# A change to a kernel

A Trainium2 kernel in Tile. Each change is traced through the code before it is run; then its result is given, and at the end why.

## The inputs

From the reference program:

~~~python
kernel_name = 'mk_conv_preact_d2_conv_nchw384_25aa02'
def setup_inputs(seed: int = 0):
    np.random.seed(seed)
    _w = jnp.asarray
    def _rec_inputs():
        import jax
        import jax.numpy as jnp
        _gk = jax.random.key(seed)
        x = -0.0001538 + 1 * jax.random.normal(jax.random.fold_in(_gk, 1), (4, 384, 64, 64), jnp.float32)
        return x
    x = _rec_inputs()
    def _L0_conv_setup():
        import jax, jax.numpy as jnp
        import numpy as np
        DIM = 384
        D_STATE = 16
        D_CONV = 4
        EXPAND = 2
        D_INNER = EXPAND * DIM
        DT_RANK = DIM // 16
        B_SZ, H_SP, W_SP = (4, 64, 64)
        def _silu(v):
            return v * jax.nn.sigmoid(v)
        key = jax.random.key(seed)
        ks = jax.random.split(key, 12)
        s = lambda k, shape, scale: jax.random.normal(k, shape, dtype=jnp.float32) * scale
        x = jax.random.normal(ks[0], (B_SZ, DIM, H_SP, W_SP), dtype=jnp.float32)
        inputs = {'x': x, 'ln_w': jnp.ones((DIM,), jnp.float32), 'ln_b': jnp.zeros((DIM,), jnp.float32), 'in_proj_w': s(ks[1], (2 * D_INNER, DIM), DIM ** (-0.5)), 'conv_w': s(ks[2], (D_INNER, 1, D_CONV), D_CONV ** (-0.5)), 'conv_b': s(ks[3], (D_INNER,), 0.02), 'x_proj_w': s(ks[4], (DT_RANK + 2 * D_STATE, D_INNER), D_INNER ** (-0.5)), 'dt_w': s(ks[5], (D_INNER, DT_RANK), DT_RANK ** (-0.5)), 'dt_b': s(ks[6], (D_INNER,), 0.5) - 4.0, 'A_log': jnp.log(jnp.broadcast_to(jnp.arange(1, D_STATE + 1, dtype=jnp.float32), (D_INNER, D_STATE))), 'D': jnp.ones((D_INNER,), jnp.float32), 'out_proj_w': s(ks[7], (DIM, D_INNER), D_INNER ** (-0.5))}
        return inputs
    _L0_conv_all = _L0_conv_setup()
    _L0_conv_in = {k: v for k, v in _L0_conv_all.items() if k in ('ln_w', 'ln_b', 'in_proj_w', 'conv_w', 'conv_b', 'x_proj_w', 'dt_w', 'dt_b', 'A_log', 'D', 'out_proj_w', )}
    del _L0_conv_all
    def _L1_conv_setup():
        import jax, jax.numpy as jnp
        import numpy as np
        K, P, S, HEADS = (3, 1, 2, 12)
        key = jax.random.key(seed)
        ks = jax.random.split(key, 6)
        B, C, H, W = (8, 384, 64, 64)
        k4h = K ** 4 * HEADS
        return {'x': jax.random.normal(ks[0], (B, C, H, W), jnp.float32), 'attn_w': jax.random.normal(ks[1], (k4h, C), jnp.float32) * 0.02, 'attn_b': jnp.zeros((k4h,), jnp.float32), 'conv_w': jax.random.normal(ks[2], (K * K * C, C), jnp.float32) * np.sqrt(2.0 / (K * K * C)), 'proj_w': jax.random.normal(ks[3], (C, C), jnp.float32) * 0.02, 'proj_b': jnp.zeros((C,), jnp.float32)}
    _L1_conv_all = _L1_conv_setup()
    _L1_conv_in = {k: v for k, v in _L1_conv_all.items() if k in ('attn_w', 'attn_b', 'conv_w', 'proj_w', 'proj_b', )}
    del _L1_conv_all
    return {
        "x": x,
        "L0_conv_ln_w": _L0_conv_in["ln_w"],
        "L0_conv_ln_b": _L0_conv_in["ln_b"],
        "L0_conv_in_proj_w": _L0_conv_in["in_proj_w"],
        "L0_conv_conv_w": _L0_conv_in["conv_w"],
        "L0_conv_conv_b": _L0_conv_in["conv_b"],
        "L0_conv_x_proj_w": _L0_conv_in["x_proj_w"],
        "L0_conv_dt_w": _L0_conv_in["dt_w"],
        "L0_conv_dt_b": _L0_conv_in["dt_b"],
        "L0_conv_A_log": _L0_conv_in["A_log"],
        "L0_conv_D": _L0_conv_in["D"],
        "L0_conv_out_proj_w": _L0_conv_in["out_proj_w"],
        "L1_conv_attn_w": _L1_conv_in["attn_w"],
        "L1_conv_attn_b": _L1_conv_in["attn_b"],
        "L1_conv_conv_w": _L1_conv_in["conv_w"],
        "L1_conv_proj_w": _L1_conv_in["proj_w"],
        "L1_conv_proj_b": _L1_conv_in["proj_b"],
    }
~~~

## The kernel

This version passes the check below. Parts that the changes do not touch are left out, as marked.

~~~python
import concourse.bass as bass
import concourse.tile as tile
from concourse import mybir
from concourse._compat import with_exitstack
F32 = mybir.dt.float32
AF = mybir.ActivationFunctionType
ALU = mybir.AluOpType
AX = mybir.AxisListType
P = 128
C = 384
NCB = C // P
DI = 768
NJ = DI // P
NS = 16
RK = 24
KC = 4
TM = 241
CG = 32
NQ = DI // CG
NG = NS // 4
# ... lines 21 to 81 stand in the diff
    lnb = load("lnb", [P, NCB])
    win = load("win", [P, NCB, 2 * DI])
    cw = load("cw", [P, NJ, KC])
# ... lines 85 to 93 stand in the diff
    wout = load("wout", [P, NJ, NCB, P])
    cdiag = wp.tile([P, NJ, KC, P], F32, tag="cdiag", name="cdiag")
# ... lines 96 to 324 stand in the diff
    B, _, H, W = out.shape
    NR = 4
    NW = W // 2
    NT = H // (2 * NR)
    ROWS = 2 * NR + 1
    NA = HEADS * KK * KK
    NH = NA // 2
    scale = float(HD) ** -0.5
    _, ident, _, _ = consts
    wp = ctx.enter_context(tc.tile_pool(name="wp1", bufs=1))
    io = ctx.enter_context(tc.tile_pool(name="io1", bufs=2))
    act = ctx.enter_context(tc.tile_pool(name="act1", bufs=2))
    pa = ctx.enter_context(tc.tile_pool(name="pa", bufs=1, space=bass.MemoryType.PSUM))
    pv = ctx.enter_context(tc.tile_pool(name="pv", bufs=2, space=bass.MemoryType.PSUM))
    pt = ctx.enter_context(tc.tile_pool(name="pt", bufs=2, space=bass.MemoryType.PSUM))
    po = ctx.enter_context(tc.tile_pool(name="po", bufs=2, space=bass.MemoryType.PSUM))
    def load(name, shape):
        t = wp.tile(shape, F32, tag=name, name=name)
        nc.sync.dma_start(t, w[name])
        return t
    wa = load("wa", [P, NCB, NA])
    ab = load("ab", [1, NA])
    wv = load("wv", [P, NCB, KK, C])
    wpr = load("wpr", [P, NCB, NCB, P])
    pb = load("pb", [P, NCB])
    ones = wp.tile([1, P], F32, tag="ones", name="ones")
    nc.gpsimd.memset(ones, 1.0)
    nc.vector.tensor_scalar_mul(wa, wa, 0.25)
    carry = None
    for b in range(B):
        for t in range(NT):
            first, last = t == 0, t == NT - 1
            lo = 1 if first else 0
            xr = io.tile([P, NCB, ROWS, W], F32, tag="xr", name="xr")
            for cb in range(NCB):
                nc.sync.dma_start(
                    xr[:, cb, lo:, :],
                    x1[b, :, (2 * NR * t + lo - 1) * W : (2 * NR * t + ROWS - 1) * W].rearrange(
                        "(p cb) (r w) -> p cb r w", cb=NCB, w=W
                    )[:, cb],
                )
            xp = act.tile([P, 3, NCB, ROWS, NW], F32, tag="xp", name="xp")
            nc.gpsimd.memset(xp[:, 0, :, :, 0:1], 0.0)
            if first:
                nc.gpsimd.memset(xp[:, :, :, 0, :], 0.0)
            for kj in range(3):
                j0 = 1 if kj == 0 else 0
                w0 = 2 * j0 + kj - 1
                for odd in range(2):
                    r0 = 1 if odd else 2 * lo
                    i0 = NR + 1 if odd else lo
                    i1 = ROWS if odd else NR + 1
                    nc.scalar.activation(
                        xp[:, kj, :, i0:i1, j0:],
                        xr[:, :, r0:ROWS:2, w0 : W - 2 + kj : 2],
                        AF.Identity,
                        bias=bi1[:, b : b + 1],
                        scale=sc1[:, b : b + 1],
                    )
            xf = xp.rearrange("p kj cb r w -> p kj cb (r w)")
            def pixel(q):
                ki, kj = divmod(q, 3)
                row = (0, NR + 1, 1)[ki]
                return xf[:, kj, :, row * NW : (row + NR) * NW]
            t2 = act.tile([P, NCB, NR * NW], F32, tag="t2", name="t2")
            t3 = act.tile([P, NCB, NR * NW], F32, tag="t3", name="t3")
            nc.vector.tensor_add(t2, pixel(4), pixel(5))
            nc.vector.tensor_add(t3, pixel(7), pixel(8))
            nc.vector.tensor_add(t2, t2, t3)
            psa = pa.tile([P, 2, 512], F32, tag="psa", name="psa")
            for h in range(2):
                nc.tensor.matmul(
                    psa[:, h, :NH], ones, ab[:, h * NH : (h + 1) * NH], start=True, stop=False
                )
                for cb in range(NCB):
                    nc.tensor.matmul(
                        psa[:, h, :NH],
                        t2[:, cb, :],
                        wa[:, cb, h * NH : (h + 1) * NH],
                        start=False,
                        stop=(cb == NCB - 1),
                    )
            at = act.tile([P, 2, NH // KK, KK], F32, tag="at", name="at")
            mx = act.tile([P, 2, NH // KK], F32, tag="mx", name="mx")
            for h in range(2):
                logits = psa[:, h, :NH].rearrange("p (a q) -> p a q", q=KK)
                nc.vector.reduce_max(mx[:, h, :], logits, AX.X)
                nc.vector.tensor_sub(
                    at[:, h], logits, mx[:, h, :].unsqueeze(2).to_broadcast([P, NH // KK, KK])
                )
            nc.scalar.activation(at, at, AF.Exp, scale=scale)
            rs = act.tile([P, 2, NH // KK], F32, tag="rs", name="rs1")
            nc.vector.reduce_sum(rs, at, AX.X)
            nc.vector.reciprocal(rs, rs)
            nc.vector.tensor_mul(at, at, rs.unsqueeze(3).to_broadcast([P, 2, NH // KK, KK]))
            a4 = at.rearrange("p h a q -> p (h a q)").rearrange("p (n o q) -> p n o q", n=HEADS, q=KK)
            acc = act.tile([P, KK, C], F32, tag="acc", name="acc")
            for q in range(KK):
                pix = pixel(q)
                psv = pv.tile([P, C], F32, tag="psv", name="psv")
# ... lines 425 to 432 left out
                prod = acc if q == 0 else act.tile([P, KK, C], F32, tag="prod", name="prod", bufs=3)
                nc.vector.tensor_mul(
                    prod.rearrange("p o (n d) -> p n o d", d=HD),
                    a4[:, :, :, q : q + 1].to_broadcast([P, HEADS, KK, HD]),
                    psv.rearrange("p (n d) -> p n d", d=HD).unsqueeze(2).to_broadcast([P, HEADS, KK, HD]),
# ... lines 438 to 442 left out
            if first:
# ... lines 444 to 447 left out
            for o in range(KK):
                ki, kj = divmod(o, 3)
                pst = pt.tile([P, NCB, P], F32, tag="pst", name="pst")
                for cb in range(NCB):
                    nc.tensor.transpose(pst[:, cb, :], acc[:, o, cb * P : (cb + 1) * P], ident)
                dst = fold[:, :, ki : ki + 2 * NR - 1 : 2, kj : kj + W - 1 : 2]
                nc.vector.tensor_add(dst, dst, pst.rearrange("p cb (r w) -> p cb r w", w=NW))
            carry = fold
            ot = io.tile([P, NCB, ROWS, W], F32, tag="ot", name="ot")
            spans = [(lo, 2 * NR)] + ([(2 * NR, ROWS)] if last else [])
            for r0, r1 in spans:
                n = (r1 - r0) * W
                for cb in range(NCB):
                    pso = po.tile([P, 512], F32, tag="pso", name="pso")
                    for cc in range(NCB):
                        nc.tensor.matmul(
                            pso[:, :n],
                            wpr[:, cc, cb, :],
                            fold[:, cc, r0:r1, 1 : W + 1],
                            start=(cc == 0),
                            stop=(cc == NCB - 1),
                        )
                    nc.vector.scalar_tensor_tensor(
                        ot[:, cb, r0:r1, :],
                        pso[:, :n].rearrange("p (r w) -> p r w", w=W),
                        pb[:, cb : cb + 1],
                        xr[:, cb, r0:r1, :],
                        ALU.add,
                        ALU.add,
                    )
            hi = spans[-1][1]
            y0 = 2 * NR * t - 1
            for cb in range(NCB):
                nc.sync.dma_start(
                    out[b].rearrange("(p cb) h w -> p cb h w", cb=NCB)[:, cb, y0 + lo : y0 + hi, :],
                    ot[:, cb, lo:hi, :],
                )
@with_exitstack
def layers(ctx, tc, w, out):
    nc = tc.nc
    x = w["x"]
    B, _, H, W = x.shape
    dram = ctx.enter_context(tc.tile_pool(name="dram", bufs=1, space=bass.MemoryType.DRAM))
    cp = ctx.enter_context(tc.tile_pool(name="cp", bufs=1))
    x1 = dram.tile([B, C, H * W], F32, tag="x1", name="x1")
    blk12 = cp.tile([P, P], F32, tag="blk12", name="blk12")
    nc.sync.dma_start(blk12, w["blk12"])
    ident = cp.tile([P, P], F32, tag="ident", name="ident")
    nc.sync.dma_start(ident, w["ident"])
    eps = cp.tile([P, 1], F32, tag="eps", name="eps")
    nc.gpsimd.memset(eps, 1e-5)
    one = cp.tile([P, 1], F32, tag="one", name="one")
    nc.gpsimd.memset(one, 1.0)
    sc1 = cp.tile([P, B], F32, tag="sc1", name="sc1")
    bi1 = cp.tile([P, B], F32, tag="bi1", name="bi1")
    consts = (blk12, ident, eps, one)
    mamba_layer(tc, x.rearrange("b c h w -> b c (h w)"), w, x1, sc1, bi1, consts)
    outlook_layer(tc, x1, w, out, sc1, bi1, consts)
def layouts(inputs):
    import numpy as np
    g = {k: np.asarray(v) for k, v in inputs.items()}
    c = np.ascontiguousarray
    def inner(v):
        v = v.reshape(NJ, P, *v.shape[1:])
        return c(np.swapaxes(v, 0, 1))
    a = {}
    a["x"] = c(g["x"])
    a["lnw"] = c(g["L0_conv_ln_w"].reshape(P, NCB))
    a["lnb"] = c(g["L0_conv_ln_b"].reshape(P, NCB))
    a["win"] = c(g["L0_conv_in_proj_w"].T.reshape(P, NCB, 2 * DI))
    a["cw"] = inner(g["L0_conv_conv_w"].reshape(DI, KC))
    a["cbias"] = inner(g["L0_conv_conv_b"])
    wx = g["L0_conv_x_proj_w"]
    a["wx"] = inner(np.concatenate([wx[RK:], wx[:RK]], 0).T)
    a["wdt"] = c(g["L0_conv_dt_w"].T)
    a["dtb"] = inner(g["L0_conv_dt_b"])
    a["alog"] = c(
        g["L0_conv_A_log"].reshape(NQ, CG, NG, 4).transpose(3, 1, 0, 2).reshape(P, NQ, NG)
    )
    a["dvec"] = inner(g["L0_conv_D"])
    a["wout"] = c(inner(g["L0_conv_out_proj_w"].T).reshape(P, NJ, P, NCB).transpose(0, 1, 3, 2))
    a["wa"] = c(g["L1_conv_attn_w"].T.reshape(P, NCB, -1))
    a["ab"] = c(g["L1_conv_attn_b"].reshape(1, -1))
    a["wv"] = c(g["L1_conv_conv_w"].reshape(KK, C, C).transpose(2, 0, 1).reshape(P, NCB, KK, C))
    wpr = g["L1_conv_proj_w"].T.reshape(NCB, P, P, NCB)
    a["wpr"] = c(wpr.transpose(1, 0, 3, 2))
    a["pb"] = c(g["L1_conv_proj_b"].reshape(P, NCB))
    f = np.float32
    a["ident"] = np.eye(P, dtype=f)
    a["avg"] = np.full((P, P), 1.0 / C, f)
# ... lines 538 to 546 stand in the diff
    import concourse.bacc as bacc
    from concourse.bass_utils import run_bass_kernel_spmd
    arrays = {f"in_{k}": v for k, v in layouts(inputs).items()}
    nc = bacc.Bacc("TRN2", target_bir_lowering=False, num_devices=1)
    w = {
        k[3:]: nc.dram_tensor(k, v.shape, F32, kind="ExternalInput").ap() for k, v in arrays.items()
    }
    out = nc.dram_tensor("out", arrays["in_x"].shape, F32, kind="ExternalOutput").ap()
    with tile.TileContext(nc) as tc:
        layers(tc, w, out)
    r = run_bass_kernel_spmd(nc, [arrays], core_ids=[0])
    return r.results[0]["out"]
~~~

## The check

Each version is built for the chip and then run in the instruction-level simulator with its race detector on. The run must end, and the outputs must be finite and agree with the reference within bounds. A version can fail by a data race, a semaphore race, a deadlock, NaN or inf, wrong values, a read of memory that it has not written, or a refusal by the build. The simulator fills memory that was never written with NaN and refuses most reads of bytes that still belong to an earlier tile. Tile gives a tile its slot at its first write; tiles of one tag take their slots in the order in which the code first writes them, while other ready work may be reordered; a deadlock over slots is found when the kernel is built.

## Change 1, to the kernel above

~~~diff
--- before.py
+++ after.py
@@ -21,61 +21,82 @@
 HEADS = 12
 HD = C // HEADS
 KK = 9
-def group_norm_coeffs(nc, small, psum, blk12, eps, mv, sc, bi):
+class InOrder:
+    def __init__(self, tc, engine):
+        self.tc = tc
+        self.engine = engine
+    def __getattr__(self, name):
+        issue = getattr(self.engine, name)
+        def call(*args, **kwargs):
+            return self.tc.keep_in_program_order(issue(*args, **kwargs))
+        return call
+def group_norm_coeffs(pe, ve, gp, small, psum, blk12, mhalf, mv, sc, bi):
     pm = psum.tile([P, 2, TM], F32, tag="mm", name="pm")
     for cb in range(NCB):
-        nc.tensor.matmul(pm[:, 0, 0:1], blk12, mv[:, cb, 0:1], start=(cb == 0), stop=(cb == NCB - 1))
+        pe.matmul(pm[:, 0, 0:1], blk12, mv[:, cb, 0:1], start=(cb == 0), stop=(cb == NCB - 1))
     mg = small.tile([P, 1], F32, tag="mg", name="mg")
-    nc.vector.tensor_copy(mg, pm[:, 0, 0:1])
+    ve.tensor_copy(mg, pm[:, 0, 0:1])
     dev = small.tile([P, NCB], F32, tag="dev", name="dev")
-    nc.vector.tensor_scalar(dev, mv[:, :, 0], mg, None, ALU.subtract)
-    nc.vector.tensor_mul(dev, dev, dev)
-    nc.vector.tensor_add(dev, dev, mv[:, :, 1])
+    ve.tensor_scalar(dev, mv[:, :, 0], mg, None, ALU.subtract)
+    ve.tensor_mul(dev, dev, dev)
+    ve.tensor_add(dev, dev, mv[:, :, 1])
     pv = psum.tile([P, 2, TM], F32, tag="mm", name="pv")
     for cb in range(NCB):
-        nc.tensor.matmul(pv[:, 0, 0:1], blk12, dev[:, cb : cb + 1], start=(cb == 0), stop=(cb == NCB - 1))
-    sd = small.tile([P, 1], F32, tag="sd", name="sd")
-    nc.scalar.activation(sd, pv[:, 0, 0:1], AF.Sqrt, bias=eps)
-    nc.vector.reciprocal(sc, sd)
-    nc.vector.scalar_tensor_tensor(bi, mg, -1.0, sc, ALU.mult, ALU.mult)
+        pe.matmul(pv[:, 0, 0:1], blk12, dev[:, cb : cb + 1], start=(cb == 0), stop=(cb == NCB - 1))
+    ve.tensor_scalar_add(sc, pv[:, 0, 0:1], 1e-5)
+    gp.tensor_tensor(sc, sc, mhalf, ALU.pow)
+    ve.scalar_tensor_tensor(bi, mg, -1.0, sc, ALU.mult, ALU.mult)
 @with_exitstack
 def mamba_layer(ctx, tc, x, w, x1, sc1, bi1, consts):
     nc = tc.nc
     B, _, L = x.shape
     blk12, ident, eps, one = consts
+    pe, ve, ae, gp, sp = (
+        InOrder(tc, e) for e in (nc.tensor, nc.vector, nc.scalar, nc.gpsimd, nc.sync)
+    )
     wp = ctx.enter_context(tc.tile_pool(name="wp", bufs=1))
     small = ctx.enter_context(tc.tile_pool(name="small", bufs=2))
-    io = ctx.enter_context(tc.tile_pool(name="io", bufs=4))
+    io = ctx.enter_context(tc.tile_pool(name="io", bufs=3))
     front = ctx.enter_context(tc.tile_pool(name="front", bufs=1))
     cross = ctx.enter_context(tc.tile_pool(name="cross", bufs=2))
     rep = ctx.enter_context(tc.tile_pool(name="rep", bufs=3))
     scan = ctx.enter_context(tc.tile_pool(name="scan", bufs=5))
     dram = ctx.enter_context(tc.tile_pool(name="dscr", bufs=3, space=bass.MemoryType.DRAM))
     pmm = ctx.enter_context(tc.tile_pool(name="pmm", bufs=2, space=bass.MemoryType.PSUM))
-    prx = ctx.enter_context(tc.tile_pool(name="prx", bufs=1, space=bass.MemoryType.PSUM))
+    pbb = ctx.enter_context(tc.tile_pool(name="pbb", bufs=1, space=bass.MemoryType.PSUM))
     pda = ctx.enter_context(tc.tile_pool(name="pda", bufs=1, space=bass.MemoryType.PSUM))
     py = ctx.enter_context(tc.tile_pool(name="py", bufs=1, space=bass.MemoryType.PSUM))
-    def load(name, shape, engine=nc.sync):
+    def load(name, shape):
         t = wp.tile(shape, F32, tag=name, name=name)
-        engine.dma_start(t, w[name])
+        sp.dma_start(t, w[name])
         return t
+    mhalf = wp.tile([P, 1], F32, tag="mhalf", name="mhalf")
+    gp.memset(mhalf, -0.5)
+    XT = 256
+    NX = L // XT
     coeffs = {}
-    XT = 256
-    def x_stats(b):
-        st = small.tile([P, NCB, L // XT, 6], F32, tag="xst", name="xst", bufs=1)
-        for i in range(L // XT):
-            xs = io.tile([P, NCB, XT], F32, tag="xt", name="xs")
-            nc.sync.dma_start(xs, x[b, :, i * XT : (i + 1) * XT].rearrange("(p cb) l -> p cb l", cb=NCB))
-            for cb in range(NCB):
-                nc.vector.bn_stats(st[:, cb, i, :], xs[:, cb, :])
+    xstats = {}
+    def x_load(b, i):
+        if i == 0:
+            xstats[b] = small.tile([P, NCB, NX, 6], F32, tag="xst", name="xst", bufs=1)
+        xs = io.tile([P, NCB, XT], F32, tag="xt", name="xs")
+        sp.dma_start(xs, x[b, :, i * XT : (i + 1) * XT].rearrange("(p cb) l -> p cb l", cb=NCB))
+        return xs
+    def x_stat(b, i, xs):
+        st = xstats[b]
+        for cb in range(NCB):
+            ve.bn_stats(st[:, cb, i, :], xs[:, cb, :])
+    def x_coeffs(b):
         mv = small.tile([P, NCB, 2], F32, tag="mv", name="mv")
         for cb in range(NCB):
-            nc.vector.bn_aggr(mv[:, cb, :], st[:, cb].rearrange("p a s -> p (a s)"))
+            ve.bn_aggr(mv[:, cb, :], xstats[b][:, cb].rearrange("p a s -> p (a s)"))
         sc = small.tile([P, 1], F32, tag="sc0", name="sc0")
         bi = small.tile([P, 1], F32, tag="bi0", name="bi0")
-        group_norm_coeffs(nc, small, pmm, blk12, eps, mv, sc, bi)
+        group_norm_coeffs(pe, ve, gp, small, pmm, blk12, mhalf, mv, sc, bi)
         coeffs[b] = (sc, bi)
-    x_stats(0)
+    for i in range(NX):
+        x_stat(0, i, x_load(0, i))
+    x_coeffs(0)
     avg = load("avg", [P, P])
     onesc = load("onesc", [P, 1])
     lnw = load("lnw", [P, NCB])
@@ -85,9 +106,8 @@
     cbias = load("cbias", [P, NJ])
     wx = load("wx", [P, NJ, 2 * NS + RK])
     wdt = wp.tile([2 * NS + RK, DI], F32, tag="wdt", name="wdt")
-    nc.sync.dma_start(wdt[2 * NS :, :], w["wdt"])
+    sp.dma_start(wdt[2 * NS :, :], w["wdt"])
     dtb = load("dtb", [P, NJ])
-    erep = load("erep", [P, 4, P])
     ssum = load("ssum", [P, CG])
     alog = load("alog", [P, NQ, NG])
     dvec = load("dvec", [P, NJ])
@@ -96,229 +116,369 @@
     ddiag = wp.tile([P, NJ, P], F32, tag="ddiag", name="ddiag")
     for j in range(NJ):
         for k in range(KC):
-            nc.gpsimd.tensor_scalar(cdiag[:, j, k, :], ident, cw[:, j, k : k + 1], None, ALU.mult)
-        nc.gpsimd.tensor_scalar(ddiag[:, j, :], ident, dvec[:, j : j + 1], None, ALU.mult)
+            gp.tensor_scalar(cdiag[:, j, k, :], ident, cw[:, j, k : k + 1], None, ALU.mult)
+        gp.tensor_scalar(ddiag[:, j, :], ident, dvec[:, j : j + 1], None, ALU.mult)
     aneg = wp.tile([P, NQ, NG], F32, tag="aneg", name="aneg")
-    nc.scalar.activation(aneg, alog, AF.Exp)
-    nc.vector.tensor_scalar_mul(aneg, aneg, -1.0)
-    mhalf = wp.tile([P, 1], F32, tag="mhalf", name="mhalf")
-    nc.gpsimd.memset(mhalf, -0.5)
+    ae.activation(aneg, alog, AF.Exp)
+    ve.tensor_scalar_mul(aneg, aneg, -1.0)
+    chunks = [(b, ci, t0, min(TM, L - t0)) for b in range(B) for ci, t0 in enumerate(range(0, L, TM))]
+    NC = -(-L // TM)
+    NU = NQ // 2
     halo = {}
-    def front_part(b, t0, t):
-        sc, bi = coeffs[b]
-        xt = io.tile([P, NCB, XT], F32, tag="xt", name="xt")
-        nc.sync.dma_start(xt[:, :, :t], x[b, :, t0 : t0 + t].rearrange("(p cb) l -> p cb l", cb=NCB))
-        u = front.tile([P, NCB, TM], F32, tag="u", name="u")
-        nc.scalar.activation(u[:, :, :t], xt[:, :, :t], AF.Identity, bias=bi, scale=sc)
-        ps = pmm.tile([P, 2, TM], F32, tag="mm", name="ps_ln")
+    class Chunk:
+        pass
+    live = {}
+    def f_load(c):
+        c.xt = io.tile([P, NCB, XT], F32, tag="xt", name="xt")
+        sp.dma_start(
+            c.xt[:, :, : c.t], x[c.b, :, c.t0 : c.t0 + c.t].rearrange("(p cb) l -> p cb l", cb=NCB)
+        )
+    def f_norm(c):
+        t = c.t
+        sc, bi = coeffs[c.b]
+        c.u = u = front.tile([P, NCB, TM], F32, tag="u", name="u", bufs=2)
+        ae.activation(u[:, :, :t], c.xt[:, :, :t], AF.Identity, bias=bi, scale=sc)
+        c.ps = pmm.tile([P, 2, TM], F32, tag="mm", name="ps_ln")
         for cb in range(NCB):
-            nc.tensor.matmul(ps[:, 0, :t], avg, u[:, cb, :t], start=(cb == 0), stop=(cb == NCB - 1))
-        nc.vector.tensor_sub(u[:, :, :t], u[:, :, :t], ps[:, 0:1, :t].to_broadcast([P, NCB, t]))
-        sq = front.tile([P, NCB, TM], F32, tag="sq", name="sq")
-        nc.scalar.activation(sq[:, :, :t], u[:, :, :t], AF.Square)
-        half = (t + 1) // 2
-        spans = [(0, half), (half, t - half)]
+            pe.matmul(c.ps[:, 0, :t], avg, u[:, cb, :t], start=(cb == 0), stop=(cb == NCB - 1))
+    def f_center(c):
+        t, u = c.t, c.u
+        ve.tensor_sub(u[:, :, :t], u[:, :, :t], c.ps[:, 0:1, :t].to_broadcast([P, NCB, t]))
+        c.sq = front.tile([P, NCB, TM], F32, tag="sq", name="sq")
+        ae.activation(c.sq[:, :, :t], u[:, :, :t], AF.Square)
+    def f_var(c):
+        half = (c.t + 1) // 2
+        c.spans = [(0, half), (half, c.t - half)]
         pv = pmm.tile([P, 2, TM], F32, tag="mm", name="ps_var")
-        vs = front.tile([P, 2], F32, tag="vs", name="vs")
-        for i, (k0, n) in enumerate(spans):
+        for i, (k0, n) in enumerate(c.spans):
             for cb in range(NCB):
-                nc.tensor.matmul(
-                    pv[:n, 0, i : i + 1], sq[:, cb, k0 : k0 + n], onesc, start=(cb == 0), stop=(cb == NCB - 1)
-                )
-            nc.vector.tensor_scalar_add(vs[:n, i : i + 1], pv[:n, 0, i : i + 1], 1e-5)
-            nc.gpsimd.tensor_tensor(vs[:n, i : i + 1], vs[:n, i : i + 1], mhalf[:n], ALU.pow)
-        pr = pmm.tile([P, 2, TM], F32, tag="mm", name="ps_rs")
-        for i, (k0, n) in enumerate(spans):
-            nc.tensor.matmul(
-                pr[:, 0, k0 : k0 + n],
-                vs[:n, i : i + 1].to_broadcast([n, P]),
+                pe.matmul(
+                    pv[:n, i, 0:1], c.sq[:, cb, k0 : k0 + n], onesc, start=(cb == 0), stop=(cb == NCB - 1)
+                )
+        c.vs = front.tile([P, 2], F32, tag="vs", name="vs")
+        for i, (k0, n) in enumerate(c.spans):
+            ve.tensor_scalar_add(c.vs[:n, i : i + 1], pv[:n, i, 0:1], 1e-5)
+    def f_root(c):
+        for i, (k0, n) in enumerate(c.spans):
+            gp.tensor_tensor(c.vs[:n, i : i + 1], c.vs[:n, i : i + 1], mhalf[:n], ALU.pow)
+        c.ps = pmm.tile([P, 2, TM], F32, tag="mm", name="ps_rs")
+        for i, (k0, n) in enumerate(c.spans):
+            pe.matmul(
+                c.ps[:, 0, k0 : k0 + n],
+                c.vs[:n, i : i + 1].to_broadcast([n, P]),
                 ident[:n, :n],
                 start=True,
                 stop=True,
             )
-        nc.vector.tensor_mul(u[:, :, :t], u[:, :, :t], pr[:, 0:1, :t].to_broadcast([P, NCB, t]))
+    def f_scale(c):
+        t, u = c.t, c.u
+        ve.tensor_mul(u[:, :, :t], u[:, :, :t], c.ps[:, 0:1, :t].to_broadcast([P, NCB, t]))
         for cb in range(NCB):
-            nc.scalar.activation(
+            ae.activation(
                 u[:, cb, :t], u[:, cb, :t], AF.Identity, bias=lnb[:, cb : cb + 1], scale=lnw[:, cb : cb + 1]
             )
-        def project(jj):
-            pp = pmm.tile([P, 2, TM], F32, tag="mm", name="ps_in")
-            for h in range(2):
-                for cb in range(NCB):
-                    nc.tensor.matmul(
-                        pp[:, h, :t],
-                        win[:, cb, (2 * jj + h) * P : (2 * jj + h + 1) * P],
-                        u[:, cb, :t],
-                        start=(cb == 0),
-                        stop=(cb == NCB - 1),
-                    )
-            return pp
-        xb = front.tile([P, NJ, KC - 1 + TM], F32, tag="xb", name="xb")
-        if t0 == 0:
-            nc.vector.memset(xb[:, :, 0 : KC - 1], 0.0)
-        else:
-            nc.scalar.copy(xb[:, :, 0 : KC - 1], halo[b])
-        for jj in range(NJ // 2):
-            pp = project(jj)
-            nc.scalar.copy(xb[:, 2 * jj : 2 * jj + 2, KC - 1 : KC - 1 + t], pp[:, :, :t])
-        if t0 + t < L:
-            halo[b] = small.tile([P, NJ, KC - 1], F32, tag="halo", name="halo")
-            nc.scalar.copy(halo[b], xb[:, :, t : t + KC - 1])
-        xc = cross.tile([P, NJ, TM], F32, tag="xc", name="xc")
-        for jj in range(NJ // 2):
-            pp = pmm.tile([P, 2, TM], F32, tag="mm", name="ps_cv")
-            for h in range(2):
-                j = 2 * jj + h
-                for k in range(KC):
-                    nc.tensor.matmul(
-                        pp[:, h, :t], cdiag[:, j, k, :], xb[:, j, k : k + t], start=(k == 0), stop=(k == KC - 1)
-                    )
-                nc.scalar.activation(xc[:, j, :t], pp[:, h, :t], AF.Identity, bias=cbias[:, j : j + 1])
-        zs = cross.tile([P, NJ, TM], F32, tag="zs", name="zs")
-        for jj in range(NJ // 2):
-            pp = project(NJ // 2 + jj)
-            nc.scalar.copy(zs[:, 2 * jj : 2 * jj + 2, :t], pp[:, :, :t])
-        nc.scalar.activation(xc[:, :, :t], xc[:, :, :t], AF.Silu)
-        nc.scalar.activation(zs[:, :, :t], zs[:, :, :t], AF.Silu)
+    def project(c, jj, dst):
+        t = c.t
+        pp = pmm.tile([P, 2, TM], F32, tag="mm", name="ps_in")
+        for h in range(2):
+            for cb in range(NCB):
+                pe.matmul(
+                    pp[:, h, :t],
+                    win[:, cb, (2 * jj + h) * P : (2 * jj + h + 1) * P],
+                    c.u[:, cb, :t],
+                    start=(cb == 0),
+                    stop=(cb == NCB - 1),
+                )
+        ae.copy(dst, pp[:, :, :t])
+    def f_x(c, jj):
+        t = c.t
+        if jj == 0:
+            c.xb = front.tile([P, NJ, KC - 1 + TM], F32, tag="xb", name="xb")
+            if c.t0 == 0:
+                ve.memset(c.xb[:, :, 0 : KC - 1], 0.0)
+            else:
+                ae.copy(c.xb[:, :, 0 : KC - 1], halo[c.b])
+        project(c, jj, c.xb[:, 2 * jj : 2 * jj + 2, KC - 1 : KC - 1 + t])
+        if jj == NJ // 2 - 1 and c.t0 + t < L:
+            halo[c.b] = small.tile([P, NJ, KC - 1], F32, tag="halo", name="halo")
+            ae.copy(halo[c.b], c.xb[:, :, t : t + KC - 1])
+    def f_conv(c, jj):
+        t = c.t
+        if jj == 0:
+            c.xc = cross.tile([P, NJ, TM], F32, tag="xc", name="xc", bufs=3)
+        pp = pmm.tile([P, 2, TM], F32, tag="mm", name="ps_cv")
+        for h in range(2):
+            j = 2 * jj + h
+            for k in range(KC):
+                pe.matmul(
+                    pp[:, h, :t], cdiag[:, j, k, :], c.xb[:, j, k : k + t], start=(k == 0), stop=(k == KC - 1)
+                )
+        for h in range(2):
+            j = 2 * jj + h
+            ae.activation(c.xc[:, j, :t], pp[:, h, :t], AF.Identity, bias=cbias[:, j : j + 1])
+    def f_z(c, jj):
+        if jj == 0:
+            c.zs = cross.tile([P, NJ, TM], F32, tag="zs", name="zs", bufs=3)
+        project(c, NJ // 2 + jj, c.zs[:, 2 * jj : 2 * jj + 2, : c.t])
+    def f_gates(c):
+        t = c.t
+        ae.activation(c.xc[:, :, :t], c.xc[:, :, :t], AF.Silu)
+        ae.activation(c.zs[:, :, :t], c.zs[:, :, :t], AF.Silu)
+    def f_bc(c):
+        t = c.t
         px = pmm.tile([P, 2, TM], F32, tag="mm", name="ps_xd")
         for j in range(NJ):
-            nc.tensor.matmul(
-                px[: 2 * NS + RK, 0, :t], wx[:, j, :], xc[:, j, :t], start=(j == 0), stop=(j == NJ - 1)
+            pe.matmul(
+                px[: 2 * NS + RK, 0, :t], wx[:, j, :], c.xc[:, j, :t], start=(j == 0), stop=(j == NJ - 1)
             )
-        xd = front.tile([2 * NS + RK, TM], F32, tag="xd", name="xd", bufs=2)
-        nc.scalar.copy(xd[:, :t], px[: 2 * NS + RK, 0, :t])
+        c.xd = front.tile([2 * NS + RK, TM], F32, tag="xd", name="xd")
+        ae.copy(c.xd[:, :t], px[: 2 * NS + RK, 0, :t])
         bcd = dram.tile([2, NG, 4, TM], F32, tag="bcd", name="bcd")
-        nc.sync.dma_start(bcd[:, :, :, :t].rearrange("k g r t -> (k g r) t"), xd[: 2 * NS, :t])
-        bc = []
-        for k in range(2):
-            m = cross.tile([P, NG, TM], F32, tag=f"bc{k}", name=f"bc{k}")
-            for r in range(4):
-                nc.sync.dma_start(
-                    m[CG * r : CG * (r + 1), :, :t], bcd[k, :, r, :t].unsqueeze(0).to_broadcast([CG, NG, t])
-                )
-            bc.append(m)
-        dt = front.tile([P, NJ, TM], F32, tag="dt", name="dt")
+        sp.dma_start(bcd[:, :, :, :t].rearrange("k g r t -> (k g r) t"), c.xd[: 2 * NS, :t])
+        c.bcd = bcd
+    def f_dt(c):
+        t = c.t
+        c.dt = front.tile([P, NJ, TM], F32, tag="dt", name="dt")
         for jj in range(NJ // 2):
             pp = pmm.tile([P, 2, TM], F32, tag="mm", name="ps_dt")
             for h in range(2):
                 j = 2 * jj + h
-                nc.tensor.matmul(
-                    pp[:, h, :t], wdt[2 * NS :, j * P : (j + 1) * P], xd[2 * NS :, :t], start=True, stop=True
-                )
-                nc.scalar.activation(dt[:, j, :t], pp[:, h, :t], AF.Identity, bias=dtb[:, j : j + 1])
-        nc.scalar.activation(dt[:, :, :t], dt[:, :, :t], AF.Softplus)
-        dtx = cross.tile([P, NJ, TM], F32, tag="dtx", name="dtx")
-        nc.vector.tensor_mul(dtx[:, :, :t], dt[:, :, :t], xc[:, :, :t])
-        dtd = dram.tile([NJ, P, TM], F32, tag="dtd", name="dtd")
-        nc.sync.dma_start(dtd[:, :, :t].rearrange("j p t -> p j t"), dt[:, :, :t])
-        dxd = dram.tile([NJ, P, TM], F32, tag="dxd", name="dxd")
-        nc.sync.dma_start(dxd[:, :, :t].rearrange("j p t -> p j t"), dtx[:, :, :t])
-        return xc, zs, dtx, bc, dtd, dxd
+                pe.matmul(
+                    pp[:, h, :t], wdt[2 * NS :, j * P : (j + 1) * P], c.xd[2 * NS :, :t], start=True, stop=True
+                )
+            for h in range(2):
+                j = 2 * jj + h
+                ae.activation(c.dt[:, j, :t], pp[:, h, :t], AF.Identity, bias=dtb[:, j : j + 1])
+        c.bc = []
+        for k in range(2):
+            m = cross.tile([P, NG, TM], F32, tag=f"bc{k}", name=f"bc{k}")
+            for r in range(4):
+                sp.dma_start(
+                    m[CG * r : CG * (r + 1), :, :t], c.bcd[k, :, r, :t].unsqueeze(0).to_broadcast([CG, NG, t])
+                )
+            c.bc.append(m)
+    def f_softplus(c):
+        t = c.t
+        ae.activation(c.dt[:, :, :t], c.dt[:, :, :t], AF.Softplus)
+        c.dtd = dram.tile([NJ, P, TM], F32, tag="dtd", name="dtd")
+        sp.dma_start(c.dtd[:, :, :t].rearrange("j p t -> p j t"), c.dt[:, :, :t])
+    def f_dtx(c):
+        t = c.t
+        dtx = front.tile([P, NJ, TM], F32, tag="dtx", name="dtx")
+        ve.tensor_mul(dtx[:, :, :t], c.dt[:, :, :t], c.xc[:, :, :t])
+        c.dxd = dram.tile([NJ, P, TM], F32, tag="dxd", name="dxd")
+        sp.dma_start(c.dxd[:, :, :t].rearrange("j p t -> p j t"), dtx[:, :, :t])
+    plan = {
+        0: [f_load],
+        1: [f_norm],
+        2: [f_center],
+        3: [f_var],
+        4: [f_root],
+        5: [f_scale],
+        6: [lambda c: f_x(c, 0)],
+        7: [lambda c: f_x(c, 1)],
+        8: [lambda c: f_x(c, 2)],
+        9: [lambda c: f_conv(c, 0)],
+        10: [lambda c: f_conv(c, 1)],
+        11: [lambda c: f_conv(c, 2)],
+        12: [lambda c: f_z(c, 0)],
+        13: [lambda c: f_z(c, 1)],
+        14: [lambda c: f_z(c, 2), f_gates],
+        15: [f_bc],
+        16: [f_dt],
+        17: [f_softplus, f_dtx],
+    }
+    def front_parts(s):
+        for k in (s // NU + 1, s // NU + 2):
+            if 0 <= k < len(chunks):
+                for part in plan.get(s - NU * (k - 2), []):
+                    if k not in live:
+                        c = live[k] = Chunk()
+                        c.b, c.ci, c.t0, c.t = chunks[k]
+                    part(live[k])
     das = [pda.tile([P, NG * (1 + TM)], F32, tag=f"da{i}", name=f"da{i}") for i in range(2)]
-    turn = [0, None]
+    zeroed = [None, None]
+    bp = pbb.tile([P, 2, TM], F32, tag="bp", name="bp")
+    ND = NG // 2
+    units = {}
     states = {}
-    def scan_part(b, t0, t, parts, st1, ci):
-        xc, zs, dtx, (bb, cc), dtd, dxd = parts
-        seg = 1 + t
-        if turn[1] != t:
-            for d in das:
-                nc.vector.memset(d[:, : NG * seg].rearrange("p (g s) -> p g s", s=seg)[:, :, 0:1], 0.0)
-            turn[1] = t
-        if t0 == 0:
-            states[b] = small.tile([P, NQ, NG], F32, tag="st", name="st")
-            nc.vector.memset(states[b], 0.0)
-        st = states[b]
-        xr = io.tile([P, NCB, XT], F32, tag="xr", name="xr", bufs=2)
-        nc.sync.dma_start(xr[:, :, :t], x[b, :, t0 : t0 + t].rearrange("(p cb) l -> p cb l", cb=NCB))
-        for j in range(NJ):
+    sums = {}
+    class Unit:
+        def __init__(self, n):
+            k, m = divmod(n, NU)
+            self.c = live[k]
+            self.t = self.c.t
+            self.seg = 1 + self.t
+            self.j, h = divmod(m, 2)
+            self.i0 = 2 * h
+            self.q0 = 4 * self.j + self.i0
+            self.first = h == 0
+    def unit(n):
+        if not 0 <= n < NU * len(chunks):
+            return None
+        if n not in units:
+            units[n] = Unit(n)
+        return units[n]
+    def s_fetch(n):
+        u, u2 = unit(n), unit(n + 1)
+        c, t = u.c, u.t
+        u.dtr = u2.dtr = rep.tile([P, 4, TM], F32, tag="dtr", name="dtr")
+        u.dxr = u2.dxr = rep.tile([P, 4, TM], F32, tag="dxr", name="dxr")
+        for m, d in ((u.dxr, c.dxd), (u.dtr, c.dtd)):
+            for r in range(4):
+                sp.dma_start(
+                    m[CG * r : CG * (r + 1), :, :t], d[u.j, :, :t].rearrange("(i c) t -> c i t", c=CG)
+                )
+    def s_inputs(u):
+        c, t = u.c, u.t
+        if c.t0 == 0 and u.q0 == 0:
+            states[c.b] = small.tile([P, NQ, NG], F32, tag="st", name="st")
+            ve.memset(states[c.b], 0.0)
+        u.st = states[c.b]
+        u.h = scan.tile([P, 2 * NG * (1 + TM)], F32, tag="h", name="h")
+        u.h4 = u.h[:, : 2 * NG * u.seg].rearrange("p (k g s) -> p k g s", k=2, g=NG)
+        ae.copy(u.h4[:, :, :, 0:1], u.st[:, u.q0 : u.q0 + 2, :].unsqueeze(3))
+        gp.tensor_mul(
+            u.h4[:, :, ND:, 1:],
+            u.dxr[:, u.i0 : u.i0 + 2, :t].unsqueeze(2).to_broadcast([P, 2, NG - ND, t]),
+            c.bc[0][:, ND:, :t].unsqueeze(1).to_broadcast([P, 2, NG - ND, t]),
+        )
+    def s_inputs2(u):
+        t = u.t
+        ve.tensor_mul(
+            u.h4[:, :, :ND, 1:],
+            u.dxr[:, u.i0 : u.i0 + 2, :t].unsqueeze(2).to_broadcast([P, 2, ND, t]),
+            bp[:, :, :t].unsqueeze(1).to_broadcast([P, 2, ND, t]),
+        )
+    def s_decay(u, k):
+        da, seg = das[k], u.seg
+        if zeroed[k] != seg:
+            ve.memset(da[:, : NG * seg].rearrange("p (g s) -> p g s", s=seg)[:, :, 0:1], 0.0)
+            zeroed[k] = seg
+        for g in range(NG):
+            ae.activation(
+                da[:, g * seg + 1 : (g + 1) * seg],
+                u.dtr[:, u.i0 + k, : u.t],
+                AF.Exp,
+                scale=aneg[:, u.q0 + k, g : g + 1],
+            )
+    def s_scan(u, k):
+        hk = u.h[:, k * NG * u.seg : (k + 1) * NG * u.seg]
+        ve.tensor_tensor_scan(hk, das[k][:, : NG * u.seg], hk, 0.0, ALU.mult, ALU.add)
+    def s_save(u):
+        ae.copy(u.st[:, u.q0 : u.q0 + 2, :].unsqueeze(3), u.h4[:, :, :, u.t : u.t + 1])
+    def s_outputs(u):
+        gp.tensor_mul(
+            u.h4[:, :, :, 1:], u.h4[:, :, :, 1:], u.c.bc[1][:, :, : u.t].unsqueeze(1).to_broadcast([P, 2, NG, u.t])
+        )
+    def s_sum(u):
+        c, t = u.c, u.t
+        if u.first:
             y = py.tile([P, TM], F32, tag="y", name="y")
-            nc.tensor.matmul(y[:, :t], ddiag[:, j, :], xc[:, j, :t], start=True, stop=False, skip_group_check=True)
-            dtr = rep.tile([P, 4, TM], F32, tag="dtr", name="dtr")
-            dxr = rep.tile([P, 4, TM], F32, tag="dxr", name="dxr")
-            for m, d in ((dtr, dtd), (dxr, dxd)):
-                for r in range(4):
-                    nc.sync.dma_start(
-                        m[CG * r : CG * (r + 1), :, :t], d[j, :, :t].rearrange("(i c) t -> c i t", c=CG)
-                    )
-            for i0 in range(0, 4, 2):
-                q0 = 4 * j + i0
-                rx = prx.tile([P, 2, TM], F32, tag="rx", name="rx")
-                for k in range(2):
-                    nc.tensor.matmul(rx[:, k, :t], erep[:, i0 + k, :], dtx[:, j, :t], start=True, stop=True)
-                h = scan.tile([P, 2 * NG * (1 + TM)], F32, tag="h", name="h")
-                h4 = h[:, : 2 * NG * seg].rearrange("p (k g s) -> p k g s", k=2, g=NG)
-                nc.scalar.copy(h4[:, :, :, 0:1], st[:, q0 : q0 + 2, :].unsqueeze(3))
-                nd = NG // 2
-                nc.gpsimd.tensor_mul(
-                    h4[:, :, nd:, 1:],
-                    dxr[:, i0 : i0 + 2, :t].unsqueeze(2).to_broadcast([P, 2, NG - nd, t]),
-                    bb[:, nd:, :t].unsqueeze(1).to_broadcast([P, 2, NG - nd, t]),
-                )
-                nc.vector.tensor_mul(
-                    h4[:, :, :nd, 1:],
-                    rx[:, :, :t].unsqueeze(2).to_broadcast([P, 2, nd, t]),
-                    bb[:, :nd, :t].unsqueeze(1).to_broadcast([P, 2, nd, t]),
-                )
-                for k in range(2):
-                    da = das[turn[0] % 2]
-                    turn[0] += 1
-                    for g in range(NG):
-                        nc.scalar.activation(
-                            da[:, g * seg + 1 : (g + 1) * seg],
-                            dtr[:, i0 + k, :t],
-                            AF.Exp,
-                            scale=aneg[:, q0 + k, g : g + 1],
-                        )
-                    hk = h[:, k * NG * seg : (k + 1) * NG * seg]
-                    nc.vector.tensor_tensor_scan(hk, da[:, : NG * seg], hk, 0.0, ALU.mult, ALU.add)
-                nc.scalar.copy(st[:, q0 : q0 + 2, :].unsqueeze(3), h4[:, :, :, t : t + 1])
-                nc.gpsimd.tensor_mul(
-                    h4[:, :, :, 1:], h4[:, :, :, 1:], cc[:, :, :t].unsqueeze(1).to_broadcast([P, 2, NG, t])
-                )
-                for g in range(NG):
-                    for k in range(2):
-                        i = i0 + k
-                        nc.tensor.matmul(
-                            y[CG * i : CG * (i + 1), :t],
-                            ssum,
-                            h4[:, k, g, 1:],
-                            start=False,
-                            stop=(g == NG - 1),
-                            skip_group_check=True,
-                        )
-            nc.vector.tensor_mul(zs[:, j, :t], y[:, :t], zs[:, j, :t])
-        for c0 in range(0, NCB, 2):
-            n = min(2, NCB - c0)
-            po = pmm.tile([P, 2, TM], F32, tag="mm", name="ps_out")
-            for i in range(n):
-                for j in range(NJ):
-                    nc.tensor.matmul(
-                        po[:, i, :t], wout[:, j, c0 + i, :], zs[:, j, :t], start=(j == 0), stop=(j == NJ - 1)
-                    )
-            nc.vector.tensor_add(xr[:, c0 : c0 + n, :t], xr[:, c0 : c0 + n, :t], po[:, :n, :t])
+            sums[0] = y
+            pe.matmul(y[:, :t], ddiag[:, u.j, :], c.xc[:, u.j, :t], start=True, stop=False, skip_group_check=True)
+        y = sums[0]
+        for g in range(NG):
+            for k in range(2):
+                i = u.i0 + k
+                pe.matmul(
+                    y[CG * i : CG * (i + 1), :t],
+                    ssum,
+                    u.h4[:, k, g, 1:],
+                    start=False,
+                    stop=(g == NG - 1),
+                    skip_group_check=True,
+                )
+        u.y = y
+    def s_gate(u):
+        c, t = u.c, u.t
+        ve.tensor_mul(c.zs[:, u.j, :t], u.y[:, :t], c.zs[:, u.j, :t])
+    st1 = {}
+    def e_load(c):
+        c.xr = io.tile([P, NCB, XT], F32, tag="xr", name="xr", bufs=2)
+        sp.dma_start(
+            c.xr[:, :, : c.t], x[c.b, :, c.t0 : c.t0 + c.t].rearrange("(p cb) l -> p cb l", cb=NCB)
+        )
+    def e_project(c, c0):
+        t = c.t
+        n = min(2, NCB - c0)
+        po = pmm.tile([P, 2, TM], F32, tag="mm", name="ps_out")
+        for i in range(n):
+            for j in range(NJ):
+                pe.matmul(
+                    po[:, i, :t], wout[:, j, c0 + i, :], c.zs[:, j, :t], start=(j == 0), stop=(j == NJ - 1)
+                )
+        c.po = po
+    def e_add(c, c0):
+        t = c.t
+        n = min(2, NCB - c0)
+        ve.tensor_add(c.xr[:, c0 : c0 + n, :t], c.xr[:, c0 : c0 + n, :t], c.po[:, :n, :t])
+    def e_store(c):
+        t = c.t
+        if c.ci == 0:
+            st1[c.b] = small.tile([P, NCB, NC, 6], F32, tag="st1", name="st1")
         for cb in range(NCB):
-            nc.vector.bn_stats(st1[:, cb, ci, :], xr[:, cb, :t])
-        nc.sync.dma_start(x1[b, :, t0 : t0 + t].rearrange("(p cb) l -> p cb l", cb=NCB), xr[:, :, :t])
-    chunks = [(t0, min(TM, L - t0)) for t0 in range(0, L, TM)]
-    steps = [(b, ci, *c) for b in range(B) for ci, c in enumerate(chunks)]
-    st1 = None
-    parts = front_part(0, *chunks[0])
-    for i, (b, ci, t0, t) in enumerate(steps):
-        if ci == 0:
-            st1 = small.tile([P, NCB, len(chunks), 6], F32, tag="st1", name="st1", bufs=1)
-        if ci == 1 and b + 1 < B:
-            x_stats(b + 1)
-        following = None
-        if i + 1 < len(steps):
-            nb, _, n0, n = steps[i + 1]
-            following = front_part(nb, n0, n)
-        scan_part(b, t0, t, parts, st1, ci)
-        parts = following
-        if t0 + t == L:
+            ve.bn_stats(st1[c.b][:, cb, c.ci, :], c.xr[:, cb, :t])
+        sp.dma_start(x1[c.b, :, c.t0 : c.t0 + t].rearrange("(p cb) l -> p cb l", cb=NCB), c.xr[:, :, :t])
+        if c.t0 + t == L:
+            b = c.b
             mv = small.tile([P, NCB, 2], F32, tag="mv", name="mv1")
             for cb in range(NCB):
-                nc.vector.bn_aggr(mv[:, cb, :], st1[:, cb].rearrange("p a s -> p (a s)"))
-            group_norm_coeffs(nc, small, pmm, blk12, eps, mv, sc1[:, b : b + 1], bi1[:, b : b + 1])
+                ve.bn_aggr(mv[:, cb, :], st1[b][:, cb].rearrange("p a s -> p (a s)"))
+            group_norm_coeffs(pe, ve, gp, small, pmm, blk12, mhalf, mv, sc1[:, b : b + 1], bi1[:, b : b + 1])
+    pending = {}
+    last = NU * len(chunks)
+    for s in range(-2 * NU, last + NU):
+        k, m = divmod(s, NU)
+        if 0 <= k < len(chunks) and m == 2:
+            e_load(live[k])
+        if m % 2 == 0 and unit(s + 4) is not None:
+            s_fetch(s + 4)
+        if (u := unit(s + 1)) is not None:
+            s_inputs2(u)
+        if m == NU - 2 and 0 <= k + 1 < len(chunks):
+            c = live[k + 1]
+            ae.copy(bp[:, :, : c.t], c.bc[0][:, :ND, : c.t])
+        if (u := unit(s - 3)) is not None and not u.first:
+            s_gate(u)
+        for i in range(2):
+            if (u := unit(s)) is not None:
+                s_scan(u, i)
+                if i == 1:
+                    s_save(u)
+            if (u := unit(s + 1)) is not None:
+                s_decay(u, i)
+        if (u := unit(s - 1)) is not None:
+            s_outputs(u)
+        if (u := unit(s + 2)) is not None:
+            s_inputs(u)
+        u = unit(s - 2)
+        if u is not None and not u.first:
+            s_sum(u)
+        front_parts(s)
+        e = k - 1
+        if 0 <= e < len(chunks):
+            c = live[e]
+            if m == 4:
+                e_project(c, 0)
+            if m == 5:
+                e_add(c, 0)
+                e_project(c, 2)
+            if m == 6:
+                e_add(c, 2)
+                e_store(c)
+        if u is not None and u.first:
+            s_sum(u)
+        if 0 <= k < len(chunks):
+            b, ci = chunks[k][:2]
+            if b + 1 < B:
+                if ci < NX // 2:
+                    if m in (1, 7):
+                        pending[b + 1] = x_load(b + 1, 2 * ci + m // 7)
+                    if m in (4, 10):
+                        x_stat(b + 1, 2 * ci + m // 10, pending[b + 1])
+                elif ci == NX // 2 and m == 0:
+                    x_coeffs(b + 1)
 @with_exitstack
 def outlook_layer(ctx, tc, x1, w, out, sc1, bi1, consts):
     nc = tc.nc
@@ -538,9 +698,6 @@
     a["blk12"] = np.kron(np.eye(P // 4, dtype=f), np.full((4, 4), 1.0 / 12.0, f)).astype(f)
     a["onesc"] = np.full((P, 1), 1.0 / C, f)
     r = np.arange(P)
-    a["erep"] = c(
-        np.stack([(r[:, None] == CG * i + r[None, :] % CG).astype(f) for i in range(4)], 1)
-    )
     a["ssum"] = (r[:, None] % CG == np.arange(CG)[None, :]).astype(f)
     return a
 def kernel(**inputs):
~~~

### Trace

1. Hunks in diff order.
   - `InOrder` wraps each engine's calls in `tc.keep_in_program_order`.
   - `group_norm_coeffs`: `sd`/Sqrt becomes add plus `pow` with `mhalf`.
   - Pools: `io` bufs 4 to 3, `prx` replaced by `pbb`.
   - `x_stats` is split into `x_load`, `x_stat`, `x_coeffs`. `erep` is gone, both from the loads and from `layouts`.
   - `front_part` becomes the `f_*` parts and `plan`. `u` gets 2 bufs, `xc`/`zs` 3, `xd` 1, and `dtx` moves to `front`.
   - `scan_part` becomes the `s_*` parts over `Unit`s, with a persistent `bp`.
   - The epilogue becomes `e_*`, and `st1` gets 2 bufs. The main loop runs s from -24 to last+11.

2. Constants: NU = 24/2 = 12. L = 4096 gives 17 chunks per batch, sixteen of t=241 and one of t=240. There are 68 chunks, NX = 16, and NC = 17, which matches the `st1` width.

3. PSUM. `pmm` takes 2 banks (1928 B per tile). `bp` takes 1, `y` 1, and each `da` is 4·242·4 = 3872 B, so 2 banks each and 4 in all. The total is 8 of 8. The build has room.

4. SBUF, bytes per partition, rounded to 32.
   - `wp`: 512+18432+96+1344+3072+128+384+9216+12288+3072+384, plus seven small tiles at 32, is 49152. `cp` is 1152.
   - `small`: mg, dev, mv, sc0, bi0 320; xst 1152; halo 192; st 768; st1 2·1248. Sum 4928.
   - `io`: 3·3072 + 2·3072 = 15360.
   - `front`: u 5824, sq 2912, vs 32, xb 5856, xd 992, dt 5792, dtx 5792. Sum 27200.
   - `cross`: 6·5792 + 4·3872 = 50240. `rep`: 6·3872 = 23232. `scan`: 5·7744 = 38720.
   - Total 209984. The Trainium skill's SBUF page gives about 208 KiB usable. It fits with about 2,800 B left.

5. Front timing. For k = s//12+1 the plan offset is m+12, and for k = s//12+2 it is m, so chunk k has offset 0 at s = 12k-24. Chunk 0: load at -24, `f_bc` -9, `f_dt` with `bc` -8, `dtd`/`dxd` stores -7. The first `s_fetch(0)` is at s=-4, after its writers. Chunk 1's load falls at -12, and chunk 67 follows the same formula. `live[k]` is created at offset 0, before any `Unit` asks for it.

6. Does a held "mm" tile block the third allocation on the in-order queues? At m=1, `ps_ln` is held. At m=2 `f_z(2)` takes the other slot and its copy frees it, then `f_center` reads `ps_ln`. At m=3, `px` and `ps_var` are each consumed at once. At m=4, after `f_dt`, `ps_rs` is held and then `e_project(c, 0)` holds the second slot. At m=5 the first "mm" event is `f_scale`, which reads `ps_rs`. `e_add(c, 0)` follows, and only then comes `e_project(c, 2)`. At m=6 `f_x(0)` takes the free slot and frees it, then `e_add(c, 2)` reads. `x_coeffs` at m=0 meets no held tile. No writer precedes the reader it needs.

7. Other rings, as s of first write and last use.
   - `h` of unit n: n-2 to n+2. The sixth, unit n+5, starts at n+3. Five suffice.
   - `dtr`/`dxr`: fetched at n-4, last use at n. The fourth fetch is at n+2.
   - `xc`: 12k-15 to 12k+12, fourth at 12k+21.
   - `zs`: 12k-12 to 12k+17, fourth at 12k+24.
   - `bc`: 12k-8 to 12k+12, third at 12k+16.
   - `u`: offsets 1 to 14, third at 25. `xb`: 6 to 11, next at 18.
   - `xr`: 12k+2 to 12k+18, third at 12k+26.
   - `xt`: `x_load` tiles live over m 1-4 and 7-10, and the chunk's over 0-1, so at most two of three.

8. Can `y`, with one buffer, deadlock? Even unit n writes it at the end of step n+2. Unit n+1 adds at n+3, and `s_gate(n+1)` reads early in step n+4. The next even unit writes at the end of step n+4, after `front_parts`. The gate comes first. Within the bank, `ddiag` alone has `start=True` over 128 partitions; the `ssum` matmuls then add, i = 0,1 and later 2,3. On bits, the PSUM page of the Trainium skill has a matmul without `first_mm` add where they are set, so the sums accumulate.

9. Is `bp` replaced too early? At s = 12k+10 `s_inputs2(unit(s + 1))` reads chunk k's B for unit 11, and below it `ae.copy(bp...)` loads chunk k+1. Step 12k+11 prepares unit 0 of k+1. Initially the copy is at s=-2 and the first read at s=-1. The copy reads `bc`, written at 12k+4. The multiply has one PSUM input and one SBUF input, legal for VectorE. ScalarE may write fp32 PSUM.

10. Does the product stay the same without `erep`? The old matmul put row 32i + p%32 of `dtx` on partition p. `dxr` gets `"(i c) t -> c i t"` on each group of 32 partitions, the same row. The values agree.

11. `das[k]`. Step s runs scan(s,0), decay(s+1,0), scan(s,1), decay(s+1,1), so each refill follows its reader, and ACT and DVE overlap on different tiles. At the change from seg 242 to 241, `zeroed[k] != seg` clears columns 0, 241, 482, 723 after the old scan. The Exps write the rest. The change back does the same.

12. States. Chunk k's unit m saves at 12k+m, and chunk k+1 reads at 12k+10+m, later. The save of column t comes in step n, before `s_outputs` overwrites it in step n+1. A new batch memsets another `st` buffer while units 10 and 11 keep `u.st`. Tile orders the cross-engine pieces of `h`: the GpSimd half at n-2, the DVE half at n-1, ACT's column 0 at n-2. All are filled before the scan at n.

13. Halo and conv: chunk k saves at offset 8, step 12k-16. Chunk k+1 reads at offset 6, step 12k-6. `f_var` puts two finished groups in columns 0 and 241 of one bank. The second start clears bits only, not data, so the first sum survives its later read.

14. Statistics: ci 0..7 load indices 2ci and 2ci+1, covering 0..15, and `x_coeffs` runs at ci=8. The next batch's first `f_norm` is at ci=15, m=1. `st1` fills ci 0..16 before `bn_aggr`. Variance plus 1e-5 to the power -0.5 equals the old reciprocal root, and it lies in SBUF when GpSimd touches it. `mhalf` is written before the first use.

15. Epilogue: the last gate of chunk k-1 is at s=12k+2 and `e_project` at 12k+4. For k=68 the loop still runs to last+11, so chunk 67 is stored.

16. Does the in-order wrapper close a cycle? Steps 6 to 8 show every reuse waiting only on earlier program lines, so one global order satisfies all queues. What `keep_in_program_order` does internally is not printed, and nothing shown contradicts its name.

17. Weighing: no certain or possible fault emerged. The riskiest new access is the single `bp`, rewritten each chunk. It is closed by `s_inputs2` standing above the copy at m = 10. Next are the doubly held "mm" slots, closed by `f_scale` before the next allocation. The SBUF margin is thin but positive. The forecast is a pass.

Verdict before the run: it passes the check (chance of passing: 86 in 100).

### Result

The version passed the check. It also gave the right result on a Trainium2 chip.

## Why change 1 passed

A near version deadlocked:

~~~text
DeadlockException: Deadlock detected!
Tile u_389 (needed by I-390, InstActivation from kernel.py::31) is waiting for a slot of tag 'u' (without tag= or offset=, a tile's tag is its name) of pool 'front' (bufs=1); all of that tag's slots are held by u_280.
If the tiles on a line above must be live at the same time, raise bufs= for their tag or give some of them another tag.
  line 712, in kernel: with tile.TileContext(nc) as tc:
~~~

From that version to this one:

~~~diff
--- before.py
+++ after.py
@@ -137,5 +137,5 @@
         t = c.t
         sc, bi = coeffs[c.b]
-        c.u = u = front.tile([P, NCB, TM], F32, tag="u", name="u")
+        c.u = u = front.tile([P, NCB, TM], F32, tag="u", name="u", bufs=2)
         ae.activation(u[:, :, :t], c.xt[:, :, :t], AF.Identity, bias=bi, scale=sc)
         c.ps = pmm.tile([P, 2, TM], F32, tag="mm", name="ps_ln")
@@ -219,5 +219,5 @@
     def f_z(c, jj):
         if jj == 0:
-            c.zs = cross.tile([P, NJ, TM], F32, tag="zs", name="zs")
+            c.zs = cross.tile([P, NJ, TM], F32, tag="zs", name="zs", bufs=3)
         project(c, NJ // 2 + jj, c.zs[:, 2 * jj : 2 * jj + 2, : c.t])
     def f_gates(c):
~~~

The rule, from the code and the message: with every call passed through `keep_in_program_order`, a tile's slot must not depend for its release on work that is queued behind the line that needs it, or behind work that depends on that line.

Chunk k's parts run from step 12k-24. Its `u` is first written at offset 1 in `f_norm` and last read at offset 14 by `f_z(c, 2)`. Chunk k+1 starts 12 steps later, so its `f_norm` stands at chunk k's offset 13. For chunks 0 and 1, the write is at s=-11 and the last read at s=-10. Two `u` tiles are live, and `bufs=2` holds both; the third is first written at offset 25.

The near version gave `u` the pool's one buffer. Its message names `u_389`, needed by an InstActivation, with the slot held by `u_280`. These are likely chunk 1's Identity activation and chunk 0's tile. The earlier kernel also had one buffer, but `front_part` finished all reads of `u` before the next call.

`zs` likewise spans 12k-12 to 12k+17. With two buffers, the third write at 12k+12 would precede `e_project(c, 2)`. `bufs=3` moves reuse to 12k+24. The message does not name `zs`, and no run of a version with only that fault is shown.

The trace in hindsight. Step 7 decided it: "`u`: offsets 1 to 14, third at 25" and "`zs`: 12k-12 to 12k+17, fourth at 12k+24" both recount correctly and close the near version's risk.

Step 16 is false in "Steps 6 to 8 show every reuse": they leave out `sq`, `vs`, `xd`, `dt`, `dtx` and the tags of pool `small`. Those close too: `xd` lives over offsets 15 to 16 and returns at 27.

Step 16 also rested on the name of `keep_in_program_order`; the result settles that doubt for this kernel. The 209984 B SBUF total in step 4 recounts correctly, and the build accepted the space.

To carry over. When a change software-pipelines chunks under forced program order, count for each tag the first-write step and the last-read step, and check that its buffers cover every tile live when a later chunk first writes that tag.
